# A change to a kernel

A Trainium2 kernel in raw Bass. Each change is traced through the code before it is run; then its result is given, and at the end why.

## The inputs

The reference program's inputs, by name, type and shape:

~~~text
L0_attn_x: float32 [8, 512, 128]
L0_attn_Wq: float32 [128, 128]
L0_attn_bq: float32 [128]
L0_attn_Wk: float32 [128, 128]
L0_attn_bk: float32 [128]
L0_attn_Wv: float32 [128, 128]
L0_attn_bv: float32 [128]
L0_attn_temperature: float32 [16, 1, 1]
L0_ffn_wqkv: float32 [2, 128, 1536]
L0_ffn_q_scale: float32 [2, 64]
L0_ffn_k_scale: float32 [2, 64]
L0_ffn_wo: float32 [2, 512, 128]
L0_ffn_ln_g: float32 [2, 128]
L0_ffn_ln_b: float32 [2, 128]
L0_ffn_w1: float32 [2, 128, 682]
L0_ffn_b1: float32 [2, 682]
L0_ffn_w2: float32 [2, 341, 128]
L0_ffn_b2: float32 [2, 128]
L0_c: float32 [8, 128]
L0_wmod: float32 [128, 768]
~~~

## The kernel

This version passes the check below. Parts that the changes do not touch are left out, as marked.

~~~python
from contextlib import ExitStack
import numpy as np
import concourse.bass as bass
from concourse import mybir
F32 = mybir.dt.float32
F32R = mybir.dt.float32r
BF16 = mybir.dt.bfloat16
ALU = mybir.AluOpType
ACT = mybir.ActivationFunctionType
AX = mybir.AxisListType
P = 128
B, T, D = 8, 512, 128
J = T // P
HA, DA = 16, 8
HQ = 4
L = 2
H, DH, W = 8, 64, 64
INNER = H * DH
PAIRS = H // 2
NW = T // W
HID = (D * 4 * 2) // 3
CH = [P, P, HID - 2 * P]
LN_EPS = 1e-5
NORM_MIN2 = 1e-24
SHIFT2 = 2.0 ** 20
MASKED = -3.0e38
A_BANKS = 4
A_UNITS = [(hh, j, q) for hh in range(HQ) for j in range(J) for q in range(HQ)]
A_ORDER = ["xT", "qT", "k", "v"] + A_UNITS
A_USE = {s: i for i, s in enumerate(A_ORDER)}
A_PER = len(A_ORDER) // A_BANKS
B_BANKS = 3
AT_UNITS = [(p, g) for p in range(PAIRS) for g in range(2)]
NU = len(AT_UNITS)
def b_order():
    out = [("x2T", 0), ("x2T", 1)]
    for l in range(L):
# ... lines 38 to 42 left out
        for n in range(len(AT_UNITS) + 2):
# ... lines 44 to 47 left out
            if n >= 2:
                out.append(("av", l, n - 2))
        out += [("wo", l), ("tok", l), ("lnT", l)]
        for c in range(3):
            out += [("gate", l, c), ("up", l, c)]
        out.append(("w2", l))
    return out + [("yT",)]
B_ORDER = b_order()
B_USE = {s: i for i, s in enumerate(B_ORDER)}
assert len(A_ORDER) % A_BANKS == 0 and len(B_ORDER) % B_BANKS == 0
B_PER = len(B_ORDER) // B_BANKS
GROUPS = [(hh, j) for hh in range(HQ) for j in range(J)]
E_RING = 3
N_W = 6
N_COLS = 2 + 3 * L + 6 * L + B
A_CHAIN = 2 + 3 + 2 + len(GROUPS)
B_CHAIN = (2 + 3) * (1 + L) + 3 * L
def build(nc, x, wmod, wqkv1, wqkv, wo, w1, w2, cols_in, rows_in_, rotary, out):
    with ExitStack() as ctx:
        def sb(name, shape, dt=F32):
            return ctx.enter_context(nc.sbuf_tensor(name, shape, dt))
        def sem(name):
            return ctx.enter_context(nc.semaphore(name))
# ... lines 71 to 89 left out
        ident = sb("ident", [P, P])
        ident_h = sb("ident_h", [P, P], BF16)
        mask = sb("mask", [P, 8 * 2 * W], BF16)
        x_sb = sb("x_sb", [P, 2, J, D])
        stats, mv = sb("stats", [P, J, 6]), sb("mv", [P, J, 2])
        var_e, logs, rstd0, tmp4 = (sb(n, [P, J]) for n in ("var_e", "logs", "rstd0", "tmp4"))
        qT = sb("qT", [D, J, P])
        hi, lo = sb("hi", [P, 2, J, D], F32R), sb("lo", [P, 2, J, D], F32R)
        k_rows = sb("k_rows", [P, HQ, HQ, T], F32R)
        v_rows = sb("v_rows", [P, HQ, T], F32R)
        neg_max = sb("neg_max", [P, len(A_UNITS)])
        z = sb("z", [P, len(A_UNITS)])
        rz = sb("rz", [P, len(A_UNITS)])
        E = sb("E", [P, E_RING, HQ, T])
        kf = E[:, 0, 0:2, :].rearrange("p n (j f) -> p n j f", j=J)
        hT = E[:, 0, 2, :].rearrange("p (j n) -> p j n", j=J)
        xn = E[:, 0, 3, :].rearrange("p (j f) -> p j f", j=J)
        qz = sb("qz", [P, HQ, J, HQ, 32])
        xn2 = sb("xn2", [P, J, D])
        stats2, mv2 = sb("stats2", [P, J, 6]), sb("mv2", [P, J, 2])
        var2, logs2, rstd02, tmp2 = (sb(n, [P, J]) for n in ("var2", "logs2", "rstd02", "tmp2"))
        y = sb("y", [D, T])
        hs = sb("hs", [D, T])
        sq = sb("sq", [P, 2, INNER])
        sinp = sb("sinp", [P, 2, INNER])
        work = sb("work", [P, 2 * J * INNER])
        qk = work[:, :].rearrange("p (i w n) -> p i w n", i=J, w=2)
        v_al = work[:, 0:J * INNER].rearrange("p (i n) -> p i n", i=J)
# ... lines 118 to 129 left out
        gated = hn
        wmod_sb = work[:, 0:6 * D]
        banks = [ctx.enter_context(nc.psum_tensor(f"bank{n}", [P, 512], F32)) for n in range(8)]
        O_BANK = banks[4]
        k_scr = nc.dram_tensor("k_scr", (HQ, HQ, 4, DA, T), F32)
        v_scr = nc.dram_tensor("v_scr", (HQ, HQ, 4, DA, T), F32)
# ... lines 136 to 140 left out
        x_loaded = sem("x_loaded")
# ... lines 142 to 157 left out
        b_var, b_log, b_rstd = sem("b_var"), sem("b_log"), sem("b_rstd")
# ... lines 159 to 171 left out
        out_ready = sem("out_ready")
        stored = sem("stored")
# ... lines 174 to 177 left out
        credited = a_free + b_free + [rows_in, av_done, parts_out, o_read, stored, ss_ready, rot_sum]
        def passed(eng, s, n):
            eng.wait_ge(s, n + 1)
        def a_take(pe, b, step):
# ... lines 182 to 191 left out
        def b_take(pe, b, step, *read):
            k, n = b_at(step)
            need = {k: n}
            for other in read:
                kk, m = b_at(other)
                need[kk] = max(need.get(kk, 0), m + 1)
            for kk, m in need.items():
                passed(pe, b_free[kk], b * B_PER + m)
            return banks[5 + k], b_full[k]
        def b_see(eng, b, step):
            k, n = b_at(step)
            eng.wait_ge(b_full[k], b * B_PER + n + 1)
            return banks[5 + k], b_free[k]
        def b_done(eng, b, *steps):
            need = {}
            for step in steps:
                k, n = b_at(step)
                need[k] = max(need.get(k, 0), n + 1)
            for k, n in need.items():
                passed(eng, b_free[k], b * B_PER + n)
        def stand(eng):
            eng.wait_ge(s_setup, 1)
        def y_done(eng, b, l, half):
# ... lines 215 to 222 left out
        def _(sp):
            def load(dst, src, s=s_w):
                sp.dma_start(dst, src).then_inc(s, 16)
            load(cols[:], cols_in, s_c)
            load(wmod_sb, wmod, s_c)
            load(wqkv1_sb[:], wqkv1)
            load(rows[:], rows_in_.partition_broadcast(P))
            load(wqkv_sb[:], wqkv)
            load(wo_sb[:], wo)
            load(w1_sb[:], w1)
            load(w2_sb[:], w2)
            for l in range(L):
                load(rot[:, l], rotary, s_rot)
            sp.wait_ge(s_mask_done, 1)
            load(mask[W:P], mask[0:W], s_mask_both)
            def a_load(b):
                stand(sp)
                passed(sp, stored, 16 * b)
                sp.dma_start(x_sb[:, b % 2], x[b].rearrange("(p j) f -> p j f", j=J)).then_inc(x_loaded, 16)
            def a_parts(b):
                passed(sp, rows_in, b * 16 * (HQ + 1))
                for n, (scr, parts) in enumerate(((k_scr, (hi, hi, lo, lo)), (v_scr, (hi, lo, hi, lo)))):
                    sp.wait_ge(parts_ready, b * 2 + n + 1)
                    for t, part in enumerate(parts):
                        sp.dma_start(scr[:, :, t].rearrange("q h d s -> (q h) d s"),
                                     part[:, n].rearrange("p j f -> p (j f)").bitcast(F32)).then_inc(parts_out, 16)
                passed(sp, parts_out, b * 16 * 8 + 16 * 8)
                passed(sp, av_done, b * len(GROUPS))
                for hh in range(HQ):
                    sp.dma_start(k_rows[32 * hh:32 * hh + 32, hh].bitcast(F32),
                                 k_scr[:, hh].rearrange("q t d s -> (t d) q s")).then_inc(rows_in, 16)
                sp.dma_start(v_rows[:].bitcast(F32), v_scr[:].rearrange("q h t d s -> (h t d) q s")).then_inc(rows_in, 16)
            def b_shift_v(b, l):
                b_done(sp, b, ("v", l, J - 1))
                sp.dma_start(v_sh[W:P, :, :], v_al[0:W, :, :]).then_inc(v_shifted, 16)
                sp.dma_start(v_sh[0:W, 1:J, :], v_al[W:P, 0:J - 1, :]).then_inc(v_shifted, 16)
            def b_store(b):
                sp.wait_ge(out_ready, b + 1)
                sp.dma_start(out[b].rearrange("(p j) f -> p j f", j=J), gated).then_inc(stored, 16)
            with sp.Fori(0, B) as b:
                a_load(b)
                a_parts(b)
                for l in range(L):
                    b_shift_v(b, l)
                b_store(b)
            passed(sp, stored, 16 * B)
        @block.gpsimd
        def _(pool):
            pool.memset(ident[:], 0.0).then_inc(s_zero, 1)
# ... lines 272 to 286 left out
            def b_rotary(b, l, n):
                i, w = divmod(n, 2)
                b_done(pool, b, ("qk"[w], l, i))
                pool.tensor_tensor(qk[:, i, w, :], qk[:, i, w, :], sinp[:, n % 2, :], ALU.add).then_inc(rot_sum, 1)
            def b_probs(b, l, u):
                pool.wait_ge(rz2_ready, (b * L + l) * NU + u + 1)
                pool.tensor_tensor(pr[:, u % 2], pr[:, u % 2],
                                   rz2[:, u, :].unsqueeze(2).broadcast_to([P, 4, 2 * W]),
# ... lines 295 to 302 left out
        def _(act):
            act.wait_ge(s_c, 32)
            act.activation(cT[:, 1, :], c_col, ACT.Exp, scale=-1.0).then_inc(s_silexp, 1)
            act.wait_ge(s_setup, 1)
            act.wait_ge(s_w, 16 * N_W)
            def a_prep(b):
                act.wait_ge(a_var, b + 1)
                act.activation(logs[:], var_e[:], ACT.Ln).then_inc(a_log, 1)
                act.wait_ge(a_log, b + 1)
                act.activation(rstd0[:], logs[:], ACT.Exp, scale=-0.5).then_inc(a_rstd, 1)
                stand(act)
                bank, free = a_see(act, b, "xT")
                act.activation(hT, bank[:].rearrange("p (j n) -> p j n", j=J), ACT.Identity,
                               scale=mod_col[:, b, 0:1], bias=mod_col[:, b, 1:2]).then_inc(free, 1)
                bank, free = a_see(act, b, "qT")
                act.activation(qT[:], bank[:].rearrange("p (j n) -> p j n", j=J), ACT.Identity,
                               bias=bq_col).then_inc(free, 1)
            def a_exp(b, n):
                g, q = divmod(n, HQ)
                bank, free = a_see(act, b, A_UNITS[n])
                act.wait_ge(max_ready, b * len(A_UNITS) + n + 1)
                if q == 0:
                    passed(act, av_done, b * len(GROUPS) + max(g - E_RING + 1, 0))
                act.activation(E[:, g % E_RING, q, :], bank[:], ACT.Exp, bias=neg_max[:, n:n + 1],
                               accum_out=z[:, n:n + 1]).then_inc(free, 1)
            def b_rsqrt(b, n):
                act.wait_ge(b_var, b * (1 + L) + n + 1)
                act.activation(logs2[:], var2[:], ACT.Ln).then_inc(b_log, 1)
                act.wait_ge(b_log, b * (1 + L) + n + 1)
                act.activation(rstd02[:], logs2[:], ACT.Exp, scale=-0.5).then_inc(b_rstd, 1)
            def b_enter(b):
                b_rsqrt(b, 0)
                y_rows = y[:].rearrange("f (p j) -> f j p", j=J)
                for n in range(2):
                    stand(act)
                    bank, free = b_see(act, b, ("x2T", n))
                    act.activation(y_rows[:, 2 * n:2 * n + 2], bank[:, 0:2 * P].rearrange("p (j n) -> p j n", j=2),
                                   ACT.Identity, scale=mod_col[:, b, 2:3],
                                   bias=mod_col[:, b, 3:4]).then_inc(free, 1)
            def b_shift(b, l, half):
                y_done(act, b, l, half)
                act.activation(hs[0:W, :], y[0:W, :], ACT.Copy).then_inc(hs_low, 1)
            def b_square(b, l, n):
                i, w = divmod(n, 2)
                bank, _ = b_see(act, b, ("qk"[w], l, i))
                passed(act, ss_ready, (b * L + l) * 2 * J + max(n - 1, 0))
                act.activation(sq[:, n % 2], bank[:], ACT.Square).then_inc(sq_ready, 1)
            def b_norm(b, l):
                act.wait_ge(ss_all, b * L + l + 1)
                act.activation(nlog[:], ss[:], ACT.Ln).then_inc(ss_log, 1)
                act.wait_ge(ss_log, b * L + l + 1)
                act.activation(rn[:], nlog[:], ACT.Exp, scale=-0.5).then_inc(ss_rsqrt, 1)
            def b_heads(b, l, i):
                bank, _ = b_see(act, b, ("qT", l, i))
                act.activation(q_bd[0:W, :, 2 * i:2 * i + 2, 0, :],
                               bank[:].rearrange("p (c w t) -> p c w t", c=PAIRS, w=2)[0:W],
                               ACT.Copy).then_inc(q_low, 1)
                bank, free = b_see(act, b, ("kT", l, i))
                act.activation(kT[:, :, W + P * i:W + P * i + P], bank[:].rearrange("p (c t) -> p c t", c=PAIRS),
                               ACT.Copy).then_inc(free, 1)
            def b_values(b, l, i):
                bank, free = b_see(act, b, ("v", l, i))
                act.activation(v_al[:, i, :], bank[:], ACT.Copy).then_inc(free, 1)
            def b_exp(b, l, u):
                bank, free = b_see(act, b, ("sim", l, u))
                act.wait_ge(max2, (b * L + l) * NU + u + 1)
                if u >= 2:
                    b_see(act, b, ("pT", l, u - 2))
# ... lines 371 to 374 left out
            def b_probsT(b, l, u):
                bank, free = b_see(act, b, ("pT", l, u))
                if u >= 2:
                    b_see(act, b, ("av", l, u - 2))
                act.activation(prT[:, u % 2], bank[:].rearrange("p (w n) -> p w n", w=4), ACT.Copy).then_inc(free, 1)
            def b_ln(b, l):
                b_rsqrt(b, 1 + l)
                bank, free = b_see(act, b, ("lnT", l))
                act.activation(h2T, bank[:], ACT.Identity, scale=lng_col[l], bias=lnb_col[l]).then_inc(free, 1)
            def b_gelu(b, l, k):
                bank, free = b_see(act, b, ("gate", l, k))
                if k == 2:
                    b_done(act, b, ("up", l, 0))
                act.activation(gel[k % 2][0:CH[k]], bank[0:CH[k]], ACT.Gelu,
                               bias=b1_col[l][1][k]).then_inc(free, 1)
            with act.Fori(0, B) as b:
                a_prep(b)
                for n in range(len(A_UNITS)):
                    a_exp(b, n)
                b_enter(b)
                for l in range(L):
                    b_shift(b, l, 0)
                    for n in range(2 * J):
                        b_square(b, l, n)
                    b_norm(b, l)
                    for i in range(J):
                        b_heads(b, l, i)
                    for i in range(J):
                        b_values(b, l, i)
                    for u in range(NU + 1):
                        if u < NU:
                            b_exp(b, l, u)
                        if u >= 1:
                            b_probsT(b, l, u - 1)
                    b_shift(b, l, 1)
                    b_ln(b, l)
                    for k in range(3):
                        b_gelu(b, l, k)
        @block.vector
        def _(dve):
            def chained(s, per):
                state = [0, 0]
# ... lines 417 to 466 left out
            dve.wait_ge(s_mask_both, 16)
            dve.tensor_scalar(bk_bc, bk_bc, temp_col, None, ALU.mult).then_inc(s_setup, 1)
            dve.wait_ge(s_setup, 1)
            def var_of(src, stats, mv, var, link, ready):
                for j in range(J):
                    last = dve.bn_stats(stats[:, j, :], src[:, j, :])
                link(last)
                dve.tensor_copy(var, ident[:, 0:J])
                for j in range(J):
                    last = dve.bn_aggr(mv[:, j, :], stats[:, j, :])
                link(last)
                dve.tensor_scalar(var, mv[:, :, 1], LN_EPS, None, ALU.add).then_inc(ready, 1)
            def newton(v, r, t, link):
                link(dve.scalar_tensor_tensor(t, v, -0.5, r, ALU.mult, ALU.mult))
                link(dve.tensor_tensor(t, t, r, ALU.mult))
                link(dve.scalar_tensor_tensor(r, t, 1.5, r, ALU.add, ALU.mult))
            def normalize(dst, src, mv, rstd):
                for j in range(J):
                    last = dve.tensor_scalar(dst[:, j, :], src[:, j, :], mv[:, j, 0:1], rstd[:, j:j + 1],
                                             ALU.subtract, ALU.mult)
                return last
            def a_ln(b):
                a_start(b)
                stand(dve)
                dve.wait_ge(x_loaded, 16 * b + 16)
                xb = x_sb[:, b % 2]
                var_of(xb, stats, mv, var_e[:], a_link, a_var)
                dve.wait_ge(a_rstd, b + 1)
                newton(var_e[:], rstd0[:], tmp4[:], a_link)
                normalize(xn, xb, mv, rstd0).then_inc(xn_ready, 1)
            def a_split(b):
                for n, step in enumerate("kv"):
                    bank, free = a_see(dve, b, step)
                    src = bank[:].rearrange("p (j f) -> p j f", j=J)
                    if n == 0:
                        passed(dve, parts_out, b * 16 * 8)
                        dve.scalar_tensor_tensor(kf[:, n], src, temp_col,
                                                 bk_bc.unsqueeze(1).broadcast_to([P, J, D]),
                                                 ALU.mult, ALU.add).then_inc(free, 1)
                    else:
                        dve.tensor_tensor(kf[:, n], src, bv_bc.unsqueeze(1).broadcast_to([P, J, D]),
                                          ALU.add).then_inc(free, 1)
                    a_done(dve, b, step)
                    a_link(dve.tensor_copy(hi[:, n], kf[:, n]))
                    dve.tensor_tensor(lo[:, n], kf[:, n], hi[:, n].bitcast(F32), ALU.subtract).then_inc(parts_ready, 1)
            def a_max(b, n):
                bank, _ = a_see(dve, b, A_UNITS[n])
                dve.tensor_reduce(neg_max[:, n:n + 1], bank[:], AX.X, ALU.max, negate=True).then_inc(max_ready, 1)
            def a_weigh(b, g):
                hh, j = GROUPS[g]
                a_done(dve, b, A_UNITS[HQ * g + HQ - 1])
                a_link(dve.reciprocal(rz[:, HQ * g:HQ * g + HQ], z[:, HQ * g:HQ * g + HQ]))
                if g == 0:
                    a_done(dve, b, "qT")
                dve.tensor_tensor(qz[:, hh, j, :, DA * hh:DA * hh + DA],
                                  qT[:, j, :].rearrange("p (q h d) -> p q h d", q=HQ, h=HQ)[:, :, hh, :],
                                  rz[:, HQ * g:HQ * g + HQ].unsqueeze(2).broadcast_to([P, HQ, DA]),
                                  ALU.mult).then_inc(qz_ready, 1)
            def a_residual(b):
                passed(dve, av_done, b * len(GROUPS) + len(GROUPS))
                dve.tensor_tensor(xn, O_BANK[:].rearrange("p (j f) -> p j f", j=J),
                                  gate_bc[:, 0, b, :].unsqueeze(1).broadcast_to([P, J, D]),
                                  ALU.mult).then_inc(o_read, 1)
                passed(dve, o_read, b + 1)
                xb = x_sb[:, b % 2]
                dve.tensor_tensor(xb, xb, xn, ALU.add).then_inc(x2_ready, 1)
                a_end()
            def b_enter(b):
                b_start(b)
                stand(dve)
                dve.wait_ge(x2_ready, b + 1)
                xb = x_sb[:, b % 2]
                var_of(xb, stats2, mv2, var2[:], b_link, b_var)
                dve.wait_ge(b_rstd, b * (1 + L) + 1)
                newton(var2[:], rstd02[:], tmp2[:], b_link)
                normalize(xn2, xb, mv2, rstd02).then_inc(xn2_ready, 1)
            def b_shift(b, l, half):
                y_done(dve, b, l, half)
                dve.tensor_copy(hs[W:P, 1:T], y[W:P, 0:T - 1]).then_inc(hs_up, 1)
            def b_rotate(b, l, n):
                i, w = divmod(n, 2)
                k = (b * L + l) * 2 * J + n
                dve.wait_ge(sq_ready, k + 1)
                bank, free = b_see(dve, b, ("qk"[w], l, i))
                dve.tensor_tensor(qk[:, i, w, :].rearrange("p (h d) -> p h d", h=H),
                                  bank[:].rearrange("p (h d) -> p h d", h=H),
                                  rot[:, l, i, w, 0, :].unsqueeze(1).broadcast_to([P, H, DH]), ALU.mult)
                passed(dve, rot_sum, (b * L + l) * 2 * J + max(n - 1, 0))
                dve.tensor_tensor(sinp[:, n % 2, :].rearrange("p (h a r) -> p h a r", h=H, a=2),
                                  bank[:].rearrange("p (h a r) -> p h a r", h=H, a=2)[:, :, ::-1, :],
                                  rot[:, l, i, w, 1, :].rearrange("p (a r) -> p a r", a=2).unsqueeze(1)
                                  .broadcast_to([P, H, 2, 32]), ALU.mult).then_inc(free, 1)
                dve.tensor_reduce(ss[:, i, w, :], sq[:, n % 2, :].rearrange("p (h d) -> p h d", h=H),
                                  AX.X, ALU.add).then_inc(ss_ready, 1)
            def b_norm(b, l):
                passed(dve, ss_ready, (b * L + l + 1) * 2 * J)
                dve.tensor_scalar(ss[:], ss[:], NORM_MIN2, SHIFT2, ALU.max, ALU.mult).then_inc(ss_all, 1)
                dve.wait_ge(ss_rsqrt, b * L + l + 1)
                newton(ss[:], rn[:], nt[:], b_link)
                for i in range(J):
                    passed(dve, rot_sum, (b * L + l) * 2 * J + 2 * i + 2)
                    v = qk[:, i].rearrange("p w (h d) -> p (w h) d", h=H)
                    dve.tensor_tensor(v, v, rn[:, i].rearrange("p w h -> p (w h)").unsqueeze(2)
                                      .broadcast_to([P, 2 * H, DH]), ALU.mult).then_inc(qk_ready, 1)
            def b_heads(b, l, i):
                bank, free = b_see(dve, b, ("qT", l, i))
                dve.wait_ge(q_low, (b * L + l) * J + i + 1)
                dve.tensor_copy(q_bd[W:P, :, 2 * i:2 * i + 2, 1, :],
                                bank[:].rearrange("p (c w t) -> p c w t", c=PAIRS, w=2)[W:P]).then_inc(free, 1)
            def b_pad_v(b, l):
                b_see(dve, b, ("v", l, 0))
                dve.memset(v_sh[0:W, 0, :], 0.0).then_inc(v_pad, 1)
            def b_max(b, l, u):
                bank, _ = b_see(dve, b, ("sim", l, u))
                dve.tensor_reduce(neg2[:, u, :], bank[:].rearrange("p (w n) -> p w n", w=4), AX.X, ALU.max,
                                  negate=True).then_inc(max2, 1)
            def b_sums(b, l, u):
                b_done(dve, b, ("sim", l, u))
                dve.reciprocal(rz2[:, u, :], z2[:, u, :]).then_inc(rz2_ready, 1)
            def b_heads_out(b, l, u):
# ... lines 587 to 590 left out
                dve.tensor_copy(dst[0:W], src[0:W, :, 0, :])
                dve.tensor_copy(dst[W:P], src[W:P, :, 1, :]).then_inc(free, 1)
            def b_residual(b, l):
                bank, free = b_see(dve, b, ("wo", l))
                y_read(dve, b, l, 0)
                dve.tensor_tensor(y[:], bank[:], y[:], ALU.add).then_inc(free, 1)
            def y_read(dve, b, l, half):
                dve.wait_ge(hs_low, (b * L + l) * 2 + half + 1)
                dve.wait_ge(hs_up, (b * L + l) * 2 + half + 1)
            def b_ln(b, l):
                stand(dve)
                bank, free = b_see(dve, b, ("tok", l))
                src = bank[:].rearrange("p (j f) -> p j f", j=J)
                var_of(src, stats2, mv2, var2[:], b_link, b_var)
                dve.wait_ge(b_rstd, b * (1 + L) + 2 + l)
                newton(var2[:], rstd02[:], tmp2[:], b_link)
                normalize(hn, src, mv2, rstd02).then_inc(free, 1)
            def b_up(b, l, k):
                bank, free = b_see(dve, b, ("up", l, k))
                b_done(dve, b, ("gate", l, k))
                dve.scalar_tensor_tensor(up[k][0:CH[k]], bank[0:CH[k]], b1_col[l][0][k],
                                         gel[k % 2][0:CH[k]], ALU.add, ALU.mult).then_inc(free, 1)
            def b_down(b, l):
                bank, free = b_see(dve, b, ("w2", l))
                y_read(dve, b, l, 1)
                dve.scalar_tensor_tensor(y[:], bank[:], b2_col[l], y[:], ALU.add, ALU.add).then_inc(free, 1)
            def b_out(b):
                bank, free = b_see(dve, b, ("yT",))
                passed(dve, stored, 16 * b)
                dve.tensor_tensor(gated, bank[:].rearrange("p (j f) -> p j f", j=J),
                                  gate_bc[:, 1, b, :].unsqueeze(1).broadcast_to([P, J, D]),
                                  ALU.mult).then_inc(free, 1)
                b_done(dve, b, ("yT",))
                dve.tensor_tensor(gated, gated, x_sb[:, b % 2], ALU.add).then_inc(out_ready, 1)
                b_end()
            with dve.Fori(0, B) as b:
                a_ln(b)
                a_split(b)
                for n in range(len(A_UNITS) + 2):
                    if n < len(A_UNITS):
                        a_max(b, n)
                    if n >= 5 and (n - 5) % HQ == 0:
                        a_weigh(b, (n - 5) // HQ)
                a_residual(b)
                b_enter(b)
                for l in range(L):
                    b_shift(b, l, 0)
                    for n in range(2 * J):
                        b_rotate(b, l, n)
                    b_norm(b, l)
                    for i in range(J):
                        b_heads(b, l, i)
                    b_pad_v(b, l)
                    for u in range(NU + 2):
                        if u < NU:
                            b_max(b, l, u)
                        if 1 <= u <= NU:
                            b_sums(b, l, u - 1)
                        if u >= 2:
                            b_heads_out(b, l, u - 2)
                    b_residual(b, l)
                    b_shift(b, l, 1)
                    b_ln(b, l)
                    for k in range(3):
                        b_up(b, l, k)
                    b_down(b, l)
                b_out(b)
        @block.tensor
        def _(pe):
            pe.wait_ge(s_c, 32)
            pe.wait_ge(s_sil, 1)
# ... lines 662 to 672 left out
            pe.wait_ge(s_ident, 2)
            def a_transpose(b):
                pe.wait_ge(xn_ready, b + 1)
                bank, full = a_take(pe, b, "xT")
                for j in range(J):
                    last = pe.transpose(bank[:, P * j:P * (j + 1)], xn[:, j, :], ident[:])
                last.then_inc(full, 1)
            def a_project(b):
                a_done(pe, b, "xT")
                bank, full = a_take(pe, b, "qT")
                pe.matmul(bank[:], wq_sb, E[:, 0, 2, :], start=True, stop=True).then_inc(full, 1)
                for step, w in (("k", wk_sb), ("v", wv_sb)):
                    bank, full = a_take(pe, b, step)
                    for j in range(J):
                        last = pe.matmul(bank[:, D * j:D * (j + 1)], hT[:, j, :], w, start=True, stop=True)
                    last.then_inc(full, 1)
            def a_scores(b, n):
                hh, j, q = A_UNITS[n]
                if n == 0:
                    passed(pe, rows_in, (b + 1) * 16 * (HQ + 1))
                bank, full = a_take(pe, b, A_UNITS[n])
                pe.matmul(bank[:], k_rows[:, hh, q, P * j:P * (j + 1)], v_rows[:, q, :],
                          start=True, stop=True).then_inc(full, 1)
            def a_values(b, g):
                hh, j = GROUPS[g]
                pe.wait_ge(qz_ready, b * len(GROUPS) + g + 1)
                if g == 0:
                    passed(pe, o_read, b)
                for q in range(HQ):
                    last = pe.matmul(O_BANK[32 * q:32 * q + 32, :], qz[:, hh, j, q, :], E[:, g % E_RING, q, :],
                                     start=(g == 0), stop=(g == len(GROUPS) - 1))
                last.then_inc(av_done, 1)
            def b_enter(b):
                pe.wait_ge(xn2_ready, b + 1)
                for n in range(2):
                    bank, full = b_take(pe, b, ("x2T", n))
                    for j in range(2):
                        last = pe.transpose(bank[:, P * j:P * (j + 1)], xn2[:, 2 * n + j, :], ident[:])
                    last.then_inc(full, 1)
            def hs_wait(b, l, half):
                pe.wait_ge(hs_low, (b * L + l) * 2 + half + 1)
                pe.wait_ge(hs_up, (b * L + l) * 2 + half + 1)
            def b_project(b, l, i, w):
                bank, full = b_take(pe, b, ("qkv"[w], l, i))
                pe.matmul(bank[:], hs[:, P * i:P * (i + 1)], wqkv_sb[:, l, INNER * w:INNER * (w + 1)],
                          start=True, stop=True).then_inc(full, 1)
            def b_heads(b, l, i):
                pe.wait_ge(qk_ready, (b * L + l) * J + i + 1)
                for w in range(2):
                    bank, full = b_take(pe, b, (("qT", "kT")[w], l, i))
                    for p in range(PAIRS):
                        last = pe.transpose(bank[:, P * p:P * (p + 1)], qk[:, i, w, P * p:P * (p + 1)], ident[:])
                    last.then_inc(full, 1)
# ... lines 726 to 736 left out
            def b_probsT(b, l, u):
                pe.wait_ge(pr_ready, (b * L + l) * NU + u + 1)
                bank, full = b_take(pe, b, ("pT", l, u))
                for w in range(4):
                    last = pe.transpose(bank[:, P * w:P * (w + 1)], pr[:, u % 2, w, :], ident[:])
                last.then_inc(full, 1)
            def b_values(b, l, u):
                p, g = AT_UNITS[u]
                if u == 0:
                    pe.wait_ge(v_shifted, (b * L + l + 1) * 32)
                    pe.wait_ge(v_pad, b * L + l + 1)
                tiles = [("v", l, i) for i in range(J)] if u == 0 else []
                bank, full = b_take(pe, b, ("av", l, u), ("pT", l, u), *tiles)
                for w in range(4):
                    n = 4 * g + w
                    v = v_al[:, n // 2] if n % 2 else v_sh[:, n // 2]
                    last = pe.matmul(bank[:, P * w:P * (w + 1)], v[:, P * p:P * (p + 1)], prT[:, u % 2, w, :],
                                     start=True, stop=True)
                last.then_inc(full, 1)
            def b_project_out(b, l):
                bank, full = b_take(pe, b, ("wo", l), *(("av", l, u) for u in range(NU)))
                for p in range(PAIRS):
                    last = pe.matmul(bank[:], wo_sb[:, l, p, :], oT[:, p, :], start=(p == 0), stop=(p == PAIRS - 1))
                last.then_inc(full, 1)
            def b_ln(b, l):
                hs_wait(b, l, 1)
                bank, full = b_take(pe, b, ("tok", l))
                for i in range(J):
                    last = pe.transpose(bank[:, P * i:P * (i + 1)], hs[:, P * i:P * (i + 1)], ident[:])
                last.then_inc(full, 1)
                bank, full = b_take(pe, b, ("lnT", l), ("tok", l))
                for i in range(J):
                    last = pe.transpose(bank[:, P * i:P * (i + 1)], hn[:, i, :], ident[:])
                last.then_inc(full, 1)
            def b_hidden(b, l, k, a):
                bank, full = b_take(pe, b, (("up", "gate")[a], l, k), ("lnT", l))
                o = a * HID + P * k
                pe.matmul(bank[0:CH[k]], w1_sb[:, l, o:o + CH[k]], h2T, start=True, stop=True).then_inc(full, 1)
            def b_down(b, l):
                bank, full = b_take(pe, b, ("w2", l), *(("up", l, k) for k in range(3)))
                for k in range(3):
                    last = pe.matmul(bank[:], w2_sb[0:CH[k], l, k, :], up[k][0:CH[k]], start=(k == 0), stop=(k == 2))
                last.then_inc(full, 1)
# ... lines 780 to 782 left out
                for j in range(J):
                    last = pe.transpose(bank[:, P * j:P * (j + 1)], y_rows[:, j, :], ident[:])
                last.then_inc(full, 1)
            with pe.Fori(0, B) as b:
                a_transpose(b)
                a_project(b)
                for n in range(len(A_UNITS)):
                    a_scores(b, n)
                    if n >= 7 and (n - 7) % HQ == 0:
                        a_values(b, (n - 7) // HQ)
                a_values(b, len(GROUPS) - 1)
                b_enter(b)
                for l in range(L):
                    hs_wait(b, l, 0)
                    for i in range(J):
                        for w in range(2):
                            b_project(b, l, i, w)
                    for i in range(J):
                        b_heads(b, l, i)
                    for i in range(J):
                        b_project(b, l, i, 2)
                    for u in range(NU + 2):
                        if u < NU:
                            b_scores(b, l, u)
                        if 1 <= u <= NU:
                            b_probsT(b, l, u - 1)
                        if u >= 2:
                            b_values(b, l, u - 2)
                    b_project_out(b, l)
                    b_ln(b, l)
                    for k in range(3):
                        b_hidden(b, l, k, 1)
                        b_hidden(b, l, k, 0)
                    b_down(b, l)
                b_leave(b)
def laid_out(inputs):
    a = {n[3:]: np.asarray(v) for n, v in inputs.items()}
    cols = np.zeros((P, N_COLS), np.float32)
    cols[:, 0] = a["attn_bq"]
# ... lines 822 to 859 left out
def kernel(**inputs):
# ... lines 861 to 864 left out
    for name, a in laid_out(inputs).items():
        a = np.ascontiguousarray(a)
        arrays[f"in_{name}"] = a
        args.append(nc.dram_tensor(f"in_{name}", a.shape, mybir.dt.from_np(a.dtype), kind="ExternalInput").ap())
    out = nc.dram_tensor("out", (B, T, D), F32, kind="ExternalOutput").ap()
# ... lines 870 to 873 left out
~~~

## The check

Each version is built for the chip and then run in the instruction-level simulator with its race detector on. The run must end, and the outputs must be finite and agree with the reference within bounds. A version can fail by a data race, a semaphore race, a deadlock, NaN or inf, wrong values, a read of memory that it has not written, or a refusal by the build. The simulator fills memory that was never written with NaN and refuses most reads of bytes that still belong to an earlier tile.

## Change 1, to the kernel above

~~~diff
--- before.py
+++ after.py
@@ -24,6 +24,7 @@
 NORM_MIN2 = 1e-24
 SHIFT2 = 2.0 ** 20
 MASKED = -3.0e38
+EXP_LN = "natural_log_exp_and_others"
 A_BANKS = 4
 A_UNITS = [(hh, j, q) for hh in range(HQ) for j in range(J) for q in range(HQ)]
 A_ORDER = ["xT", "qT", "k", "v"] + A_UNITS
@@ -52,12 +53,32 @@
             out += [("gate", l, c), ("up", l, c)]
         out.append(("w2", l))
     return out + [("yT",)]
+UNITS_AFTER = {}
+for _l in range(L):
+    UNITS_AFTER.update({("rotate", _l, n): _l * (n % 2) for n in range(2 * J)})
+    UNITS_AFTER["norm", _l] = 4 * _l
+    UNITS_AFTER.update({("heads", _l, i): _l for i in range(J)})
+    UNITS_AFTER.update({("v", _l, i): 1 for i in range(J)})
+    UNITS_AFTER.update({("att", _l, n): 2 for n in range(NU)})
+    UNITS_AFTER["wo", _l] = 4
+    UNITS_AFTER["ln", _l] = 0 if _l else 2
+    UNITS_AFTER["down", _l] = 0 if _l else 2
+LEAD = 2
+LAG = 3
+def units_after(*place):
+    names = list(UNITS_AFTER)
+    if place not in UNITS_AFTER:
+        return range(0)
+    first = sum(UNITS_AFTER[n] for n in names[:names.index(place)])
+    return range(first, first + UNITS_AFTER[place])
+assert sum(UNITS_AFTER.values()) == len(A_UNITS)
 B_ORDER = b_order()
 B_USE = {s: i for i, s in enumerate(B_ORDER)}
 assert len(A_ORDER) % A_BANKS == 0 and len(B_ORDER) % B_BANKS == 0
 B_PER = len(B_ORDER) // B_BANKS
 GROUPS = [(hh, j) for hh in range(HQ) for j in range(J)]
 E_RING = 3
+X_SLOTS = 3
 N_W = 6
 N_COLS = 2 + 3 * L + 6 * L + B
 A_CHAIN = 2 + 3 + 2 + len(GROUPS)
@@ -90,7 +111,7 @@
         ident = sb("ident", [P, P])
         ident_h = sb("ident_h", [P, P], BF16)
         mask = sb("mask", [P, 8 * 2 * W], BF16)
-        x_sb = sb("x_sb", [P, 2, J, D])
+        x_sb = sb("x_sb", [P, X_SLOTS, J, D])
         stats, mv = sb("stats", [P, J, 6]), sb("mv", [P, J, 2])
         var_e, logs, rstd0, tmp4 = (sb(n, [P, J]) for n in ("var_e", "logs", "rstd0", "tmp4"))
         qT = sb("qT", [D, J, P])
@@ -105,12 +126,12 @@
         hT = E[:, 0, 2, :].rearrange("p (j n) -> p j n", j=J)
         xn = E[:, 0, 3, :].rearrange("p (j f) -> p j f", j=J)
         qz = sb("qz", [P, HQ, J, HQ, 32])
-        xn2 = sb("xn2", [P, J, D])
         stats2, mv2 = sb("stats2", [P, J, 6]), sb("mv2", [P, J, 2])
         var2, logs2, rstd02, tmp2 = (sb(n, [P, J]) for n in ("var2", "logs2", "rstd02", "tmp2"))
         y = sb("y", [D, T])
         hs = sb("hs", [D, T])
         sq = sb("sq", [P, 2, INNER])
+        xn2 = sq[:, 0].rearrange("p (j f) -> p j f", j=J)
         sinp = sb("sinp", [P, 2, INNER])
         work = sb("work", [P, 2 * J * INNER])
         qk = work[:, :].rearrange("p (i w n) -> p i w n", i=J, w=2)
@@ -236,9 +257,7 @@
             sp.wait_ge(s_mask_done, 1)
             load(mask[W:P], mask[0:W], s_mask_both)
             def a_load(b):
-                stand(sp)
-                passed(sp, stored, 16 * b)
-                sp.dma_start(x_sb[:, b % 2], x[b].rearrange("(p j) f -> p j f", j=J)).then_inc(x_loaded, 16)
+                sp.dma_start(x_sb[:, b % X_SLOTS], x[b].rearrange("(p j) f -> p j f", j=J)).then_inc(x_loaded, 16)
             def a_parts(b):
                 passed(sp, rows_in, b * 16 * (HQ + 1))
                 for n, (scr, parts) in enumerate(((k_scr, (hi, hi, lo, lo)), (v_scr, (hi, lo, hi, lo)))):
@@ -259,12 +278,24 @@
             def b_store(b):
                 sp.wait_ge(out_ready, b + 1)
                 sp.dma_start(out[b].rearrange("(p j) f -> p j f", j=J), gated).then_inc(stored, 16)
-            with sp.Fori(0, B) as b:
-                a_load(b)
-                a_parts(b)
+            def batch(b, loads=True):
+                if loads:
+                    stand(sp)
+                    passed(sp, stored, 16 * b)
+                    a_load(b + 2)
+                a_parts(b + 1)
                 for l in range(L):
                     b_shift_v(b, l)
                 b_store(b)
+            a_load(0)
+            a_load(1)
+            a_parts(0)
+            with sp.Fori(0, B - 2) as b:
+                batch(b)
+            batch(B - 2, False)
+            for l in range(L):
+                b_shift_v(B - 1, l)
+            b_store(B - 1)
             passed(sp, stored, 16 * B)
         @block.gpsimd
         def _(pool):
@@ -305,11 +336,12 @@
             act.activation(cT[:, 1, :], c_col, ACT.Exp, scale=-1.0).then_inc(s_silexp, 1)
             act.wait_ge(s_setup, 1)
             act.wait_ge(s_w, 16 * N_W)
-            def a_prep(b):
+            def a_rsqrt(b):
                 act.wait_ge(a_var, b + 1)
                 act.activation(logs[:], var_e[:], ACT.Ln).then_inc(a_log, 1)
                 act.wait_ge(a_log, b + 1)
                 act.activation(rstd0[:], logs[:], ACT.Exp, scale=-0.5).then_inc(a_rstd, 1)
+            def a_prep(b):
                 stand(act)
                 bank, free = a_see(act, b, "xT")
                 act.activation(hT, bank[:].rearrange("p (j n) -> p j n", j=J), ACT.Identity,
@@ -331,7 +363,6 @@
                 act.wait_ge(b_log, b * (1 + L) + n + 1)
                 act.activation(rstd02[:], logs2[:], ACT.Exp, scale=-0.5).then_inc(b_rstd, 1)
             def b_enter(b):
-                b_rsqrt(b, 0)
                 y_rows = y[:].rearrange("f (p j) -> f j p", j=J)
                 for n in range(2):
                     stand(act)
@@ -378,7 +409,6 @@
                     b_see(act, b, ("av", l, u - 2))
                 act.activation(prT[:, u % 2], bank[:].rearrange("p (w n) -> p w n", w=4), ACT.Copy).then_inc(free, 1)
             def b_ln(b, l):
-                b_rsqrt(b, 1 + l)
                 bank, free = b_see(act, b, ("lnT", l))
                 act.activation(h2T, bank[:], ACT.Identity, scale=lng_col[l], bias=lnb_col[l]).then_inc(free, 1)
             def b_gelu(b, l, k):
@@ -387,29 +417,54 @@
                     b_done(act, b, ("up", l, 0))
                 act.activation(gel[k % 2][0:CH[k]], bank[0:CH[k]], ACT.Gelu,
                                bias=b1_col[l][1][k]).then_inc(free, 1)
-            with act.Fori(0, B) as b:
-                a_prep(b)
-                for n in range(len(A_UNITS)):
+            def a_units(b, *place):
+                for n in units_after(*place) if b is not None else ():
                     a_exp(b, n)
+            def batch(b, nxt=None):
+                act.preload_act_table_set(EXP_LN)
+                b_rsqrt(b, 0)
+                if nxt is not None:
+                    a_rsqrt(nxt)
                 b_enter(b)
                 for l in range(L):
                     b_shift(b, l, 0)
+                    if l == 0 and nxt is not None:
+                        a_prep(nxt)
                     for n in range(2 * J):
                         b_square(b, l, n)
+                        a_units(nxt, "rotate", l, n)
+                    a_units(nxt, "norm", l)
                     b_norm(b, l)
                     for i in range(J):
                         b_heads(b, l, i)
+                        a_units(nxt, "heads", l, i)
                     for i in range(J):
                         b_values(b, l, i)
+                        a_units(nxt, "v", l, i)
                     for u in range(NU + 1):
                         if u < NU:
                             b_exp(b, l, u)
                         if u >= 1:
                             b_probsT(b, l, u - 1)
+                        a_units(nxt, "att", l, u)
+                    a_units(nxt, "wo", l)
                     b_shift(b, l, 1)
+                    b_rsqrt(b, 1 + l)
+                    a_units(nxt, "ln", l)
                     b_ln(b, l)
                     for k in range(3):
                         b_gelu(b, l, k)
+                    if l < L - 1:
+                        act.preload_act_table_set(EXP_LN)
+                    a_units(nxt, "down", l)
+            act.preload_act_table_set(EXP_LN)
+            a_rsqrt(0)
+            a_prep(0)
+            for n in range(len(A_UNITS)):
+                a_exp(0, n)
+            with act.Fori(0, B - 1) as b:
+                batch(b, b + 1)
+            batch(B - 1)
         @block.vector
         def _(dve):
             def chained(s, per):
@@ -485,12 +540,14 @@
                     last = dve.tensor_scalar(dst[:, j, :], src[:, j, :], mv[:, j, 0:1], rstd[:, j:j + 1],
                                              ALU.subtract, ALU.mult)
                 return last
-            def a_ln(b):
+            def a_var_of(b):
                 a_start(b)
                 stand(dve)
                 dve.wait_ge(x_loaded, 16 * b + 16)
-                xb = x_sb[:, b % 2]
+                xb = x_sb[:, b % X_SLOTS]
                 var_of(xb, stats, mv, var_e[:], a_link, a_var)
+            def a_normalize(b):
+                xb = x_sb[:, b % X_SLOTS]
                 dve.wait_ge(a_rstd, b + 1)
                 newton(var_e[:], rstd0[:], tmp4[:], a_link)
                 normalize(xn, xb, mv, rstd0).then_inc(xn_ready, 1)
@@ -528,15 +585,17 @@
                                   gate_bc[:, 0, b, :].unsqueeze(1).broadcast_to([P, J, D]),
                                   ALU.mult).then_inc(o_read, 1)
                 passed(dve, o_read, b + 1)
-                xb = x_sb[:, b % 2]
+                xb = x_sb[:, b % X_SLOTS]
                 dve.tensor_tensor(xb, xb, xn, ALU.add).then_inc(x2_ready, 1)
                 a_end()
             def b_enter(b):
                 b_start(b)
                 stand(dve)
                 dve.wait_ge(x2_ready, b + 1)
-                xb = x_sb[:, b % 2]
+                xb = x_sb[:, b % X_SLOTS]
                 var_of(xb, stats2, mv2, var2[:], b_link, b_var)
+            def b_enter_normalize(b):
+                xb = x_sb[:, b % X_SLOTS]
                 dve.wait_ge(b_rstd, b * (1 + L) + 1)
                 newton(var2[:], rstd02[:], tmp2[:], b_link)
                 normalize(xn2, xb, mv2, rstd02).then_inc(xn2_ready, 1)
@@ -546,6 +605,8 @@
             def b_rotate(b, l, n):
                 i, w = divmod(n, 2)
                 k = (b * L + l) * 2 * J + n
+                if l == 0 and n == 0:
+                    passed(dve, stored, 16 * b)
                 dve.wait_ge(sq_ready, k + 1)
                 bank, free = b_see(dve, b, ("qk"[w], l, i))
                 dve.tensor_tensor(qk[:, i, w, :].rearrange("p (h d) -> p h d", h=H),
@@ -597,11 +658,13 @@
             def y_read(dve, b, l, half):
                 dve.wait_ge(hs_low, (b * L + l) * 2 + half + 1)
                 dve.wait_ge(hs_up, (b * L + l) * 2 + half + 1)
+            def b_ln_var(b, l):
+                stand(dve)
+                bank, _ = b_see(dve, b, ("tok", l))
+                var_of(bank[:].rearrange("p (j f) -> p j f", j=J), stats2, mv2, var2[:], b_link, b_var)
             def b_ln(b, l):
-                stand(dve)
                 bank, free = b_see(dve, b, ("tok", l))
                 src = bank[:].rearrange("p (j f) -> p j f", j=J)
-                var_of(src, stats2, mv2, var2[:], b_link, b_var)
                 dve.wait_ge(b_rstd, b * (1 + L) + 2 + l)
                 newton(var2[:], rstd02[:], tmp2[:], b_link)
                 normalize(hn, src, mv2, rstd02).then_inc(free, 1)
@@ -616,31 +679,46 @@
                 dve.scalar_tensor_tensor(y[:], bank[:], b2_col[l], y[:], ALU.add, ALU.add).then_inc(free, 1)
             def b_out(b):
                 bank, free = b_see(dve, b, ("yT",))
-                passed(dve, stored, 16 * b)
                 dve.tensor_tensor(gated, bank[:].rearrange("p (j f) -> p j f", j=J),
                                   gate_bc[:, 1, b, :].unsqueeze(1).broadcast_to([P, J, D]),
                                   ALU.mult).then_inc(free, 1)
                 b_done(dve, b, ("yT",))
-                dve.tensor_tensor(gated, gated, x_sb[:, b % 2], ALU.add).then_inc(out_ready, 1)
+                dve.tensor_tensor(gated, gated, x_sb[:, b % X_SLOTS], ALU.add).then_inc(out_ready, 1)
                 b_end()
-            with dve.Fori(0, B) as b:
-                a_ln(b)
-                a_split(b)
-                for n in range(len(A_UNITS) + 2):
-                    if n < len(A_UNITS):
-                        a_max(b, n)
-                    if n >= 5 and (n - 5) % HQ == 0:
-                        a_weigh(b, (n - 5) // HQ)
+            def a_unit(b, n):
+                if n < len(A_UNITS):
+                    a_max(b, n)
+                if n >= HQ - 1 + LAG - 1 and (n - (HQ - 1 + LAG - 1)) % HQ == 0:
+                    a_weigh(b, (n - (HQ - 1 + LAG - 1)) // HQ)
+            def a_units(b, *place):
+                for n in units_after(*place) if b is not None else ():
+                    a_unit(b, n)
+            def a_finish(b):
+                for n in range(len(A_UNITS), len(A_UNITS) + LAG):
+                    a_unit(b, n)
                 a_residual(b)
+            def batch(b, nxt=None):
                 b_enter(b)
+                if nxt is not None:
+                    a_var_of(nxt)
+                b_enter_normalize(b)
+                if nxt is not None:
+                    a_normalize(nxt)
                 for l in range(L):
                     b_shift(b, l, 0)
+                    if l == 0 and nxt is not None:
+                        a_split(nxt)
                     for n in range(2 * J):
                         b_rotate(b, l, n)
+                        a_units(nxt, "rotate", l, n)
+                    a_units(nxt, "norm", l)
                     b_norm(b, l)
                     for i in range(J):
                         b_heads(b, l, i)
+                        a_units(nxt, "heads", l, i)
                     b_pad_v(b, l)
+                    for i in range(J):
+                        a_units(nxt, "v", l, i)
                     for u in range(NU + 2):
                         if u < NU:
                             b_max(b, l, u)
@@ -648,13 +726,29 @@
                             b_sums(b, l, u - 1)
                         if u >= 2:
                             b_heads_out(b, l, u - 2)
+                        a_units(nxt, "att", l, u)
+                    a_units(nxt, "wo", l)
                     b_residual(b, l)
                     b_shift(b, l, 1)
+                    b_ln_var(b, l)
+                    a_units(nxt, "ln", l)
                     b_ln(b, l)
                     for k in range(3):
                         b_up(b, l, k)
+                    a_units(nxt, "down", l)
+                    if l == L - 1 and nxt is not None:
+                        a_finish(nxt)
                     b_down(b, l)
                 b_out(b)
+            a_var_of(0)
+            a_normalize(0)
+            a_split(0)
+            for n in range(len(A_UNITS)):
+                a_unit(0, n)
+            a_finish(0)
+            with dve.Fori(0, B - 1) as b:
+                batch(b, b + 1)
+            batch(B - 1)
         @block.tensor
         def _(pe):
             pe.wait_ge(s_c, 32)
@@ -758,12 +852,13 @@
                 for p in range(PAIRS):
                     last = pe.matmul(bank[:], wo_sb[:, l, p, :], oT[:, p, :], start=(p == 0), stop=(p == PAIRS - 1))
                 last.then_inc(full, 1)
-            def b_ln(b, l):
+            def b_ln_in(b, l):
                 hs_wait(b, l, 1)
                 bank, full = b_take(pe, b, ("tok", l))
                 for i in range(J):
                     last = pe.transpose(bank[:, P * i:P * (i + 1)], hs[:, P * i:P * (i + 1)], ident[:])
                 last.then_inc(full, 1)
+            def b_ln_out(b, l):
                 bank, full = b_take(pe, b, ("lnT", l), ("tok", l))
                 for i in range(J):
                     last = pe.transpose(bank[:, P * i:P * (i + 1)], hn[:, i, :], ident[:])
@@ -783,24 +878,41 @@
                 for j in range(J):
                     last = pe.transpose(bank[:, P * j:P * (j + 1)], y_rows[:, j, :], ident[:])
                 last.then_inc(full, 1)
-            with pe.Fori(0, B) as b:
-                a_transpose(b)
-                a_project(b)
-                for n in range(len(A_UNITS)):
+            def a_unit(b, n):
+                if n + LEAD < len(A_UNITS):
+                    a_scores(b, n + LEAD)
+                if n >= HQ - 1 + LAG and (n - (HQ - 1 + LAG)) % HQ == 0:
+                    a_values(b, (n - (HQ - 1 + LAG)) // HQ)
+            def a_units(b, *place):
+                for n in units_after(*place) if b is not None else ():
+                    if n == 0:
+                        a_begin(b)
+                    a_unit(b, n)
+            def a_begin(b):
+                for n in range(LEAD):
                     a_scores(b, n)
-                    if n >= 7 and (n - 7) % HQ == 0:
-                        a_values(b, (n - 7) // HQ)
-                a_values(b, len(GROUPS) - 1)
+            def a_finish(b):
+                for n in range(len(A_UNITS), len(A_UNITS) + LAG):
+                    a_unit(b, n)
+            def batch(b, nxt=None):
                 b_enter(b)
+                if nxt is not None:
+                    a_transpose(nxt)
                 for l in range(L):
+                    if l == 0 and nxt is not None:
+                        a_project(nxt)
                     hs_wait(b, l, 0)
                     for i in range(J):
                         for w in range(2):
                             b_project(b, l, i, w)
+                            a_units(nxt, "rotate", l, 2 * i + w)
+                    a_units(nxt, "norm", l)
                     for i in range(J):
                         b_heads(b, l, i)
+                        a_units(nxt, "heads", l, i)
                     for i in range(J):
                         b_project(b, l, i, 2)
+                        a_units(nxt, "v", l, i)
                     for u in range(NU + 2):
                         if u < NU:
                             b_scores(b, l, u)
@@ -808,13 +920,29 @@
                             b_probsT(b, l, u - 1)
                         if u >= 2:
                             b_values(b, l, u - 2)
+                        a_units(nxt, "att", l, u)
                     b_project_out(b, l)
-                    b_ln(b, l)
+                    a_units(nxt, "wo", l)
+                    b_ln_in(b, l)
+                    a_units(nxt, "ln", l)
+                    b_ln_out(b, l)
                     for k in range(3):
                         b_hidden(b, l, k, 1)
                         b_hidden(b, l, k, 0)
+                    a_units(nxt, "down", l)
+                    if l == L - 1 and nxt is not None:
+                        a_finish(nxt)
                     b_down(b, l)
                 b_leave(b)
+            a_transpose(0)
+            a_project(0)
+            a_begin(0)
+            for n in range(len(A_UNITS)):
+                a_unit(0, n)
+            a_finish(0)
+            with pe.Fori(0, B - 1) as b:
+                batch(b, b + 1)
+            batch(B - 1)
 def laid_out(inputs):
     a = {n[3:]: np.asarray(v) for n, v in inputs.items()}
     cols = np.zeros((P, N_COLS), np.float32)
~~~

### Trace

1. Hunks in order.
- Constants: `UNITS_AFTER`, `LEAD = 2`, `LAG = 3`, `X_SLOTS = 3`, `EXP_LN`.
- `x_sb` grows from 2 to 3 slots. `xn2` becomes `sq[:, 0]`.
- SP: `a_load` loses `stand` and the `stored` wait. Loads 0 and 1 go before the loop, and `batch(b)` issues `a_load(b + 2)`, then `a_parts(b + 1)`, the shifts and the store.
- ACT: `a_rsqrt` is split off `a_prep`, table preloads are added, and A units of batch b+1 are spread through B of batch b.
- DVE: the variance and normalize parts are split, the `stored` wait moves from `b_out` to the first `b_rotate`, and A units are interleaved.
- PE: scores lead by 2, values lag by 3, and `b_ln` is split in two.

2. Unit count. For l=0: v 4, att 16, wo 4, ln 2, down 2, total 28. For l=1: rotate 4, norm 4, heads 4, v 4, att 16, wo 4, total 36. The sum is 64 = `len(A_UNITS)`, so the assert holds. Insertion order matches execution order, so `units_after` gives consecutive ranges.

3. Space. One `x_sb` slot is 4*128*4 = 2048 bytes per partition. `xn2` gave back 2048 bytes. Net growth is 0.

4. Does `xn2` on `sq[:, 0]` collide with the squares? Its reader is PE's `x2T` transpose. ACT's first write of `sq[:, 0]` follows `b_see(act, b, ("qk"[w], l, i))`, and that bank is filled after `hs_wait`, hence after `y`, hence after the `x2T` banks. In the other direction, DVE's last read of `sq` in batch b-1 is behind `passed(dve, ss_ready, ...)` in `b_norm`. `b_norm` orders both sides of the alias.

5. Is `work` still safe from the store of `gated`? The old chain ran through `a_load`. Now `if l == 0 and n == 0: passed(dve, stored, 16 * b)` stands before the first `qk` write of batch b. With the initial credit, b=1 waits for 17, that is one whole store. The Pool add and ACT's `v_al` come later through semaphores. `b_out(b)` writes after that same wait. Covered for the printed views; the `hn` line itself is left out.

6. Do the E slot 0 aliases (`kf`, `hT`, `xn`) meet group 15, whose slot is 15 % 3 = 0? `a_normalize(b+1)` follows DVE's own `a_residual(b)`, which waits for 16 more `av_done`. `hT` and `kf` for b+1 are written only after banks that PE fills after `xn_ready`. Exp of unit 0 follows scores, which need `rows_in`, which needs `parts_ready`. `qz`, `rz`, `z` and `qT` follow the same `av_done` chain.

7. Deadlock over units. In l=0 v, PE at i=0 issues scores 0, 1, 2, in bank uses 4, 5, 6. At i=2 scores 4 needs exp 0, which ACT issues after `b_values(b, l, 0)`, while DVE has passed `b_heads` and `b_pad_v`. Middle trip: PE unit 6 (att u=1) wants group 0's weights, which DVE makes at unit 5 (u=0), needing exp 3, already issued in v. Exp 12 needs group 0's `av_done`, issued at PE unit 6. Last trip: DVE unit 65 weighs group 15, PE unit 66 uses it, and both sit before `b_down`. No cycle appears in the printed lines.

8. Prologue and epilogue. SP calls `a_parts(0)`, then `a_parts(1..7)` from `batch(0..6)`. Loads are 0, 1, then 2..7 for b=0..5. Stores are 0..6 and then B-1. Counts agree with `range(0, B - 1)` on ACT, DVE and PE plus `batch(B - 1)`.

9. `x_sb` reuse. `a_load(b + 2)` writes slot (b-1) % 3 after `passed(sp, stored, 16 * b)`. That store follows the `gated` add reading the slot. The bytes are safe.

10. What removed wait went with `a_load`? The old load b waited for store b-1, which needs `out_ready`, hence DVE past its `x_loaded` wait for batch b-1. So at most one load was in flight on `x_loaded`. Now `a_load(0)` and `a_load(1)` are adjacent, with no wait between, each adding 16 to `x_loaded`. DVE's `a_var_of(0)` does `dve.wait_ge(x_loaded, 16 * b + 16)`, that is 16. Can load 1 contribute to that 16? Two DMAs of one queue complete in no fixed order; the Trainium skill's DMA page says that each engine posts its own +1, and that when two DMAs in flight share a semaphore the earlier threshold can be met by the later one's increments while data of the first is missing. Each `x_sb` load is 128 partitions, so 16 engines take part. For example, 15 posts from load 0 and 1 from load 1 give 16 while one engine's share of slot 0 is missing. `bn_stats` then reads it. `stand(dve)` does not help: it waits on `s_setup`, which no printed line makes depend on these two loads.

11. Does the loop repeat it? In `batch(b)` SP issues load b+2 once store b-1 has landed, while DVE waits for load b+1 inside its own batch b (threshold 16(b+1)+16). For b=1, SP issues load 2 in `batch(0)` ahead of the `parts_out` DMAs and store 0, and it waits for all of these before load 3. Two adjacent loads with no wait between stand only before the loop.

12. Do other shared semaphores have it? `s_c` is waited at 32 for its two loads; `parts_out` and `rows_in` are waited at full totals before new DMAs; `v_shifted` is waited at a multiple of 32 with the next pair behind it; `stored` has one DMA at a time, since DVE's step 5 wait precedes the next `out_ready`. Only `x_loaded` is waited at a partial total.

13. Chains. `a_start(b+1)` now runs between B links, with separate `a_link` and `b_link`; `chained` is left out. The chain totals per batch are unchanged. `% X_SLOTS` on a loop register and `preload_act_table_set` depend on the builder, and nothing printed shows a refusal.

14. Weighing. Data reuse, unit order and bank order hold as far as printed. The first fault met is the DVE wait for 16 on `x_loaded` with two unordered DMAs feeding it, present at the very first batch whatever the timing. The stale read of `x_sb` is a consequence of the same wait. The forecast is a semaphore race; the remaining doubt is whether the detector treats DMAs of one queue as ordered.

Verdict before the run: it fails with a semaphore race (chance of passing: 27 in 100).

### Result

The version failed with a semaphore race.

~~~text
SemaphoreRace: DVE (I-1876) waits for semaphore $113 x_loaded >= 16, which can be met by SP (I-64) (incremented it to 16) and also by SP (I-65) (incremented it to 32): on hardware the wait may pass after either.
~~~

## Trying a fix

Step 10 found this fault. SP (I-64) and SP (I-65) are `a_load(0)` and `a_load(1)`; DVE (I-1876) is the wait in `a_var_of(0)`. A repair must keep each load's posts behind the previous load's full count, before the loop and inside it.

~~~diff
--- before.py
+++ after.py
@@ -283,4 +283,5 @@
                     stand(sp)
                     passed(sp, stored, 16 * b)
+                    sp.wait_ge(x_loaded, 16 * b + 32)
                     a_load(b + 2)
                 a_parts(b + 1)
@@ -289,4 +290,5 @@
                 b_store(b)
             a_load(0)
+            sp.wait_ge(x_loaded, 16)
             a_load(1)
             a_parts(0)
~~~

Load 1 starts after count 16, and load b + 2 after 16 * b + 32, the full count of loads 0 to b + 1. Every later increment is then ordered after those that DVE's wait counts. SP waits only for loads it has already issued, so no cycle arises, and no memory or count total changes. Three slots and the early issue remain. The risk is a second fault, hidden so far, in the interleaved units or in left-out lines. Chance of passing: 77 in 100.

The patched version passed the check.

The pass confirms that the two waits on `x_loaded` suffice in the check; the patched version was not run on a chip. They cure the fault. They give up the overlap of two `x` loads; the third slot stays. "A repair must keep each load's posts behind" the previous count is too strong: a semaphore per slot of `x_sb` could serve as well, and an increment ordered after the wait itself is also safe. No run shows what either of the two waits does without the other.

## Why change 1 failed

The message says that the wait for 16 may pass after either load. The rule behind it is in the Trainium skill's DMA page: a DMA's 16 is counted per engine, so two DMAs in flight on one semaphore can fill the earlier threshold while data of the first is missing. Before the change, `passed(sp, stored, 16 * b)` stood before every load and kept at most one in flight. A chip would be harmed too by that page: `bn_stats` could read stale parts of `x_sb`.

The trace in hindsight. The forecast was right. Step 10 decided it, by asking which wait left with the old `a_load`. The message names one pair, `a_load(0)` and `a_load(1)`.

Step 4 is false in "`b_norm` orders both sides of the alias". It orders only the previous batch's squares before the new `xn2`. The new squares follow PE's reads of `xn2` through the `x2T` banks, `y` and `hs_wait`.

The result settles step 14's doubt for these two loads: the detector does not take their increments as ordered, although both are on SP's queue. Steps 7 and 13 rested partly on left-out lines; the patched version's pass shows no deadlock or build refusal in the check.

To carry over. When a prefetch is deepened, count how many DMAs can be in flight on one semaphore between its waits. If a consumer waits for less than their total, an earlier load's threshold can be met by a later load, even on one queue.
